# A change to a kernel

A Trainium2 kernel in raw Bass. Each change is traced through the code before it is run; then its result is given, and at the end why.

## The inputs

The reference program's inputs, by name, type and shape:

~~~text
L0_attn_x: float32 [8, 1024, 128]
L0_attn_prenorm_w: float32 [128]
L0_attn_postnorm_w: float32 [128]
L0_attn_in_proj_w: float32 [772, 128]
L0_attn_conv_w: float32 [512, 4]
L0_attn_conv_b: float32 [512]
L0_attn_dt_bias: float32 [4]
L0_attn_A_log: float32 [4]
L0_attn_D_param: float32 [4]
L0_attn_ssm_norm_w: float32 [256]
L0_attn_out_proj_w: float32 [128, 256]
L0_attn_gate_w: float32 [512, 128]
L0_attn_up_w: float32 [512, 128]
L0_attn_down_w: float32 [128, 512]
L0_ffn_W1: float32 [8, 128, 512]
L0_ffn_b1: float32 [8, 512]
L0_ffn_W2: float32 [8, 512, 128]
L0_ffn_b2: float32 [8, 128]
L0_ffn_Wg: float32 [128, 8]
L0_ffn_bg: float32 [8]
~~~

## The kernel

This version passes the check below. Parts that the changes do not touch are left out, as marked.

~~~python
from contextlib import ExitStack
import concourse.bass as bass
from concourse import mybir
F32 = mybir.dt.float32
I32 = mybir.dt.int32
ALU = mybir.AluOpType
EngineType = mybir.EngineType
ACT = mybir.ActivationFunctionType
AX = mybir.AxisListType.X
ds = bass.ds
P = 128
SEQS, SEQ = 8, 1024
TILES = SEQS * SEQ // P
NE, HID = 8, 512
HB = HID // P
GROUPS = 3
SIZES = ((16, 28, 20), (20, 28, 16))
FIRSTS = tuple(tuple(sum(s[:g]) for g in range(GROUPS)) for s in SIZES)
GT = max(max(s) for s in SIZES)
CALLS = 2 * GROUPS
SUB, SLOTS = 128, 256
TR = 4
GTILES = 4
# ... lines 24 to 27 left out
OUT = 8
SIZE = tuple(n for s in SIZES for n in s)
# ... lines 30 to 36 stand in the diff
QUADS = TILES // QT
CONV_DVE, CONV_PE = (0, 1, 2), 3
# ... lines 39 to 57 left out
WM_END = _at
class Steps:
    def __init__(self, eng, sem, tick=None):
        self.eng, self.sem, self.tick, self.base, self.n = eng, sem, tick, 0, 0
    def mark(self, ins):
        ins.then_inc(self.sem, 1)
        self.n += 1
    def link(self, ins):
        self.mark(ins)
        self.eng.wait_ge(self.sem, self.base + self.n)
        if self.tick is not None:
            self.eng.sem_inc(self.tick, 1)
    def enter(self, i, per):
        self.start, self.per = self.base + self.n, per
        self.base, self.n = self.start + i * per, 0
    def leave(self, turns):
        assert self.n == self.per, (self.n, self.per)
        self.base, self.n = self.start + turns * self.per, 0
def wait(eng, sem, value):
    if isinstance(value, int) and value <= 0:
        return
    eng.wait_ge(sem, value)
def bc(ap, n):
    return ap.unsqueeze(2).to_broadcast([ap.shape[0], ap.shape[1], n])
def rep(ap, n):
    return ap.unsqueeze(1).to_broadcast([ap.shape[0], n, ap.shape[1]])
def macaron(nc, x, cst, small, wmam, w1p, w2p, b2p, out):
    ctx = ExitStack()
    with ctx:
# ... lines 87 to 90 left out
        def sem(name):
            return ctx.enter_context(nc.semaphore(name))
# ... lines 93 to 97 left out
        X = sb("X", [P, TILES, P])
        CST = sb("CST", [P, C_END])
        SMALL = sb("SMALL", [P, SM_END])
        WMAM = sb("WMAM", [P, WM_END])
# ... lines 102 to 104 left out
        IDENT, TRI, LOW, UP, ONE, MINM = (CST[:, c:c + P] for c in (C_ID, C_TRI, C_LOW, C_UP, C_ONE, C_MIN))
        E8, JJ = CST[:, C_E8:C_E8 + NE], CST[:, C_J:C_J + NT]
        def sm(name):
            return SMALL[:, SM[name][0]:SM[name][1]]
        def wm(name):
            return WMAM[:, WM[name][0]:WM[name][1]]
        arena = sb("arena", [P, ARENA])
        used = {"f": 0, "m": 0}
        def at(which, shape):
            n = 1
            for s in shape:
                n *= s
            a = arena[:, used[which]:used[which] + n]
            used[which] += n
            assert used[which] <= ARENA
            if len(shape) == 2:
                a = a.rearrange("p (a b) -> p a b", a=shape[0])
# ... lines 122 to 136 stand in the diff
        st6 = sb("st6", [P, TILES, 6])
        mean = sb("mean", [P, TILES])
        rs2 = sb("rs2", [P, 2, TILES])
# ... lines 140 to 142 left out
        rb = sb("rb", [P, 12, GT])
        tb = sb("tb", [P, 8, NE])
        wtop = [sb(f"wtop{g}", [P, 2, GT]) for g in range(GROUPS)]
        pos = [sb(f"pos{g}", [P, 2, GT], I32) for g in range(GROUPS)]
        jf = sb("jf", [P, NT])
        eid = [sb(f"eid{g}", [P, NT], I32) for g in range(GROUPS)]
        DG = sb("DG", [P, 2, P])
        CW = sb("CW", [P, 4, P])
        WT = sb("WT", [P, P])
# ... lines 152 to 194 left out
        BANK = [ps(f"bank{i}") for i in range(8)]
        psT, psA, psB, psX, psR, psY, psS, psO = BANK
        psTr = [BANK[0], BANK[1]]
        psL = BANK[2]
        psC = BANK[3]
        psHid = [[BANK[2], BANK[3]], [BANK[4], BANK[5]]]
        psOut = [BANK[6], BANK[7]]
        s_cst, s_small, s_wmam, s_w1, s_out = (sem(n) for n in ("s_cst", "s_small", "s_wmam", "s_w1", "s_out"))
        s_x = [sem(f"s_x{i}") for i in range(2 * GROUPS)]
        s_zero = [sem(f"s_zero{g}") for g in range(GROUPS)]
        zero_ready = sem("zero_ready")
        pool_tick = sem("pool_tick")
        o_dve, o_pool = sem("o_dve"), sem("o_pool")
        rooted, xn_ready, xn_transposed, xnt_ready, logits_done = (
# ... lines 209 to 214 stand in the diff
        slots_turned, slots_ready, w1_ready, hidden_done, relu_act, relu_dve, rows_done, rows_ready = (
            sem(n) for n in ("slots_turned", "slots_ready", "w1_ready", "hidden_done", "relu_act", "relu_dve",
                             "rows_done", "rows_ready"))
        gathered_first = sem("gathered_first")
        gathered_mid = [sem(f"gathered_mid{q}") for q in range(GT // GTILES)]
        gathered_last = [sem(f"gathered_last{q}") for q in range(GT // GTILES)]
        combined = sem("combined")
        (m_un, m_unT, m_ut, m_ip, m_xr, m_z, m_sz, m_cvd, m_cvp, m_xc, m_va, m_ee, m_rd, m_da, m_col, m_c3, m_e3,
         m_sl, m_tx, m_r, m_xt, m_cm, m_ex, m_xd, m_xw, m_mt, m_y, m_st, m_s, m_u, m_gy, m_gt, m_gc, m_o, m_sq, m_seed,
         m_nw, m_h, m_hn, m_hT, m_ht, m_ga, m_up, m_sg, m_at, m_dn, m_xh, m_fx, m_set, m_sqh, m_alog, m_diag, m_wT,
         m_wt, m_fold, m_cw, m_hist) = (
            sem("m_" + n) for n in
            ("un unT ut ip xr z sz cvd cvp xc va ee rd da col c3 e3 sl tx r xt cm ex xd xw mt y st s u gy gt gc o sq seed"
             " nw h hn hT ht ga up sg at dn xh fx set sqh alog diag wT wt fold cw hist").split())
        block = ctx.enter_context(nc.Block())
# ... lines 230 to 235 stand in the diff
        DMAS = 16
        @block.sync
        def _(sp):
            def load_x(g):
                for h in range(2):
                    t = FIRSTS[0][g] + h * SIZES[0][g] // 2
                    tiles = slice(t, t + SIZES[0][g] // 2)
                    sp.dma_start(X[:, tiles, :], x_v[:, tiles, :]).then_inc(s_x[2 * g + h], DMAS)
            def fill(g):
                n = PAIRS[g] * SLOTS // P * P // ZERO
                sp.dma_start(xs[g].rearrange("(p a b) c -> p a (b c)", p=P, a=n), rep(zeros, n)
                             ).then_inc(s_zero[g], DMAS)
            load_x(0)
            sp.dma_start(CST[:, :], cst).then_inc(s_cst, DMAS)
            sp.dma_start(SMALL[:, :], small).then_inc(s_small, DMAS)
            load_x(1)
# ... lines 252 to 262 stand in the diff
                sp.dma_start(xt[r], xs[c][ds(j * SLOTS, SLOTS), :].rearrange("(a p) c -> p a c", p=P)
                             ).then_inc(slots_in[r], DMAS)
            def slots_store(c, j, r):
                sp.wait_ge(rows_ready, PAIR0[c] + j + 1)
                sp.dma_start(ys[c][ds(j * SLOTS, SLOTS), :].rearrange("(a p) c -> p a c", p=P), Yb[r]
                             ).then_inc(slots_out[r], DMAS)
            for f in range(2):
                for c in range(GROUPS * f, GROUPS * f + GROUPS):
                    if c % GROUPS == 0:
                        if f == 1:
                            sp.wait_ge(m_fx, QUADS)
                        sp.wait_ge(scattered[c], DMAS * 2 * SIZE[c])
# ... lines 275 to 280 left out
                    for u in range(TR):
                        if c % GROUPS < GROUPS - 1:
                            if u == 0:
                                sp.wait_ge(scattered[c + 1], DMAS * 2 * SIZE[c + 1])
                            slots_load(c + 1, u, u)
                        slots_store(c, PAIRS[c] - TR + u, u)
            for t in range(0, TILES, OUT):
                sp.wait_ge(combined, TILES + t + OUT)
                sp.dma_start(out_v[:, t:t + OUT, :], X[:, t:t + OUT, :]).then_inc(s_out, DMAS)
            sp.wait_ge(s_out, DMAS * TILES // OUT)
        @block.gpsimd
        def _(pool):
            own = Steps(pool, o_pool, pool_tick)
            pool.memset(zeros, 0.0).then_inc(zero_ready, 1)
# ... lines 295 to 301 stand in the diff
                    for w in range(2):
                        pool.indirect_dma_start(
                            out=xs[c], out_offset=bass.IndirectOffsetOnAxis(ap=pos[g][:, w, t:t + 1], axis=0),
                            in_=XN[:, BEGIN[c] + t, :], in_offset=None).then_inc(scattered[c], DMAS)
            def stored(c):
                for u in range(TR):
                    pool.wait_ge(slots_out[u], DMAS * PAIR0[c + 1] // TR)
            def fetch(c, t, rows, landed):
                for w in range(2):
                    pool.indirect_dma_start(
                        out=rows[:, w, :], out_offset=None, in_=ys[c],
# ... lines 313 to 319 stand in the diff
                    fetch(c, t, GB[0][:, t], gathered_first)
            def gather_mid(c):
                if c < GROUPS:
                    for g in range(GROUPS):
                        pool.wait_ge(s_zero[g], DMAS)
                stored(c)
                for t in range(SIZE[c]):
                    fetch(c, t, GB[1][:, t], gathered_mid[t // GTILES])
            def gather_last(c, q):
# ... lines 329 to 334 stand in the diff
                    fetch(c, t, last_rows(c, t), gathered_last[q])
            def hold(sem, value):
                if isinstance(value, int) and value <= 0:
                    return
                pool.wait_ge(sem, value)
                pool.sem_inc(pool_tick, 1)
            def softplus_a(k, u):
# ... lines 342 to 347 left out
                pool.tensor_tensor(VA, VA, V, ALU.subtract).then_inc(m_va, 1)
# ... lines 349 to 381 left out
            def residual(k, u):
                hold(m_hn, k + 1)
                hold(m_sqh, QT * k + QT)
                pool.tensor_tensor(HH[u], X[:, ds(QT * k, QT), :], HH[u], ALU.add).then_inc(m_xh, 1)
            def step(k, u, ahead, now, roots, back2):
# ... lines 387 to 399 left out
                if ahead:
                    softplus_b(k + 1, v)
                    decay(k + 1, v, 0)
                    decay(k + 1, v, 1)
# ... lines 404 to 412 stand in the diff
                        gather_last(c + 2, q)
                if f == 0:
# ... lines 415 to 426 left out
        def _(act):
            def normalise(c, m):
# ... lines 429 to 433 left out
                last.then_inc(xn_ready, 1)
            def copy_xn(c, m):
# ... lines 436 to 438 left out
                act.activation(xnT[q % 2], psTr[q % 2][:, :], ACT.Copy).then_inc(xnt_ready, 1)
            def route(c):
                n = SIZE[c]
                normalise(c, 0)
                normalise(c, 1)
                for m in range(n // GTILES):
# ... lines 445 to 458 stand in the diff
                wait(act, relu_act, free)
                wait(act, relu_dve, free)
                for a in range(2):
                    act.activation(w1c[2 * r + a], W1[:, ds(e[a], 1), :], ACT.Copy).then_inc(w1_ready, 1)
            def relu(c, j, r):
                par = r % 2
                act.wait_ge(hidden_done, 2 * (PAIR0[c] + j) + 1)
                for h in range(HB):
# ... lines 467 to 490 stand in the diff
                        slots_T(c, j + 1, (u + 1) % 2)
                    elif not last:
                        slots_T(c + 1, 0, 0)
                    relu(c, j, u)
                    if u == 0:
                        e = load_ids(EngineType.Activation, c, j + 3, 1)
                        weights(c, e, j + 3, 3)
                    elif not last:
                        if u == 1:
# ... lines 500 to 505 stand in the diff
                wait(act, m_cvp, k - 1)
                if u == 1:
                    act.activation(UT[1][:, 0:3], UT[0][:, QT * P:QT * P + 3], ACT.Copy)
                act.activation(UT[u][:, 3:515], psA[:, :], ACT.Copy, scale=sm("pre")).then_inc(m_ut, 1)
            def xr(k, u, b):
# ... lines 511 to 514 left out
                act.activation(XR[u][:, b, 3:515], (psB, psA)[b % 2][:, :], ACT.Copy).then_inc(m_xr, 1)
# ... lines 516 to 520 left out
            def xt_(k, i):
# ... lines 522 to 526 left out
                act.activation(XT[i % 2], psX[:, :], ACT.Copy).then_inc(m_xt, 1)
# ... lines 528 to 633 left out
                if ahead:
                    exp_r(n, 0)
# ... lines 636 to 648 stand in the diff
                    for k in range(-1, LATE + 1):
                        step(k, k % 2, True, k >= 0, k >= 1, k >= 2)
                    with act.Fori(0, (QUADS - 2 - LATE) // 2) as b:
# ... lines 652 to 657 left out
        def _(pe):
            pe.wait_ge(s_cst, DMAS)
            pe.wait_ge(s_small, DMAS)
            def turn_xn(c, m):
                q = QUAD0[c] + m
                pe.wait_ge(xn_ready, q + 1)
# ... lines 664 to 674 left out
            def route(c):
                quads = SIZE[c] // GTILES
                turn_xn(c, 0)
                for m in range(quads):
                    if m + 1 < quads:
                        turn_xn(c, m + 1)
                    logits(c, m)
                pe.wait_ge(chosen, c + 1)
                oh = R[4][:, 0:SIZE[c], :].rearrange("p a b -> p (a b)")
                pe.matmul(psC[:, 0:NE * SIZE[c]], UP, oh, start=True, stop=True)
                pe.matmul(psC[:, 256:256 + NE * SIZE[c]], ONE, oh, start=True, stop=True).then_inc(counted, 1)
            def turn(c, j, jj, r):
                par = r % 2
# ... lines 688 to 693 stand in the diff
                pe.wait_ge(slots_ready, PAIR0[c] + j + 1)
                for a in range(2):
                    pe.wait_ge(w1_ready, 2 * (PAIR0[c] + j) + a + 1)
                    for h in range(HB):
# ... lines 698 to 703 stand in the diff
                    for h in range(HB):
                        last = pe.matmul(psOut[par][:, a * P:(a + 1) * P],
                                         Hh[par][:, h, a * P:(a + 1) * P], W2[:, ds(e[a], 1), h, :],
# ... lines 707 to 729 stand in the diff
                        up_proj(c + 1, 0, 0)
# ... lines 731 to 745 stand in the diff
                wait(pe, m_sg, QT * (k - 3))
                wait(pe, m_sz, QT * k)
# ... lines 748 to 776 left out
            def decay(k, i):
# ... lines 778 to 784 left out
                R = (psR, psX)[i % 2]
# ... lines 786 to 947 left out
                    decay(n, 3)
# ... lines 949 to 955 stand in the diff
                    pe.wait_ge(s_w1, DMAS * 3)
                for g in range(GROUPS):
                    experts(GROUPS * f + g)
                if f == 0:
                    pe.wait_ge(m_set, 1)
                    pe.wait_ge(m_cw, 1)
# ... lines 962 to 972 left out
        def _(dve):
            own = Steps(dve, o_dve)
# ... lines 975 to 1001 left out
            def first_norm(g):
                for h in range(2):
# ... lines 1004 to 1075 stand in the diff
                for h in range(HB):
                    last = dve.tensor_scalar(Hh[par][:, h, P:2 * P], psHid[par][1][:, h * P:(h + 1) * P],
                                             w1c[2 * r + 1][:, HID + h:HID + h + 1], 0.0, ALU.add, ALU.max)
# ... lines 1079 to 1084 stand in the diff
                                             B2[:, ds(e[a], 1), :], ALU.add)
                last.then_inc(rows_ready, 1)
            def add_rows(c, rows_of, ts):
# ... lines 1088 to 1091 left out
                dve.wait_ge(o_dve, own.base + own.n)
                for t in ts:
                    xrow = X[:, BEGIN[c] + t, :]
                    dve.scalar_tensor_tensor(xrow, rows_of(t)[:, 1, :], wtop[c % GROUPS][:, 1, t:t + 1], xrow,
                                             ALU.mult, ALU.add).then_inc(combined, 1)
                if c < GROUPS:
                    dve.wait_ge(combined, BEGIN[c] + ts[-1] + 1)
                    stats(BEGIN[c] + ts[0], len(ts))
            def add_first(c, ts):
                dve.wait_ge(gathered_first, 2 * DMAS * (SIZE[0] if c == 0 else SIZE[0] + SIZE[GROUPS]))
                add_rows(c, lambda t: GB[0][:, t], ts)
            def add_mid(c, ts):
                for q in sorted({t // GTILES for t in ts}):
                    dve.wait_ge(gathered_mid[q], 2 * DMAS * GTILES * (c // GROUPS + 1))
                add_rows(c, lambda t: GB[1][:, t], ts)
            def add_last(c, q):
                dve.wait_ge(gathered_last[q], 2 * DMAS * GTILES * (c // GROUPS + 1))
# ... lines 1109 to 1113 left out
            def turn_of(c, j, jj, adds):
                last = c % GROUPS == GROUPS - 1
                e = load_ids(EngineType.DVE, c, j, 2)
                for u in range(2):
                    i = j + u
                    r = (i if isinstance(i, int) else u + adds) % TR
                    if not isinstance(i, int) or i + 1 < PAIRS[c]:
                        relu(c, i + 1, (r + 1) % TR)
                    elif not last:
                        relu(c + 1, 0, 0)
# ... lines 1124 to 1129 stand in the diff
                    if last and mid_tiles(c - 1, i):
                        add_mid(c - 1, mid_tiles(c - 1, i))
                    if c == GROUPS - 1 and i == 1:
                        norms_of(0, SIZE[0])
                    if c == GROUPS - 1 and i in (2, 3):
# ... lines 1135 to 1148 stand in the diff
                v, w = va2[:, :, t0:t0 + n], nw[:, :].rearrange("p (a b) -> p a b", a=2)[:, :, 0:n]
                link(dve.tensor_scalar(w[:, 0, :], v[:, 0, :], -LN_EPS, None, ALU.add))
                link(dve.scalar_tensor_tensor(v[:, 1, :], v[:, 0, :], RMS_EPS, w[:, 0, :], ALU.mult, ALU.add))
# ... lines 1152 to 1341 left out
            for f in range(2):
                if f == 0:
# ... lines 1344 to 1356 stand in the diff
                        link(dve.tensor_scalar(w, w, sm("ssm")[:, b:b + 1], None, ALU.mult))
                        link(dve.tensor_scalar(DG[:, b, :], IDENT, sm("dcol")[:, b:b + 1], None, ALU.mult))
                    for t in range(4):
                        w = 4 * CONV_PE + t
                        last = dve.tensor_scalar(CW[:, t, :], IDENT, sm("convw")[:, w:w + 1], None, ALU.mult)
# ... lines 1362 to 1367 stand in the diff
                if mid_tiles(GROUPS * f + 1, PAIRS[GROUPS * f + 2]):
                    add_mid(GROUPS * f + 1, mid_tiles(GROUPS * f + 1, PAIRS[GROUPS * f + 2]))
# ... lines 1370 to 1388 left out
def kernel(L0_attn_x, L0_attn_prenorm_w, L0_attn_postnorm_w, L0_attn_in_proj_w, L0_attn_conv_w, L0_attn_conv_b,
# ... lines 1390 to 1416 left out
    wmam = np.concatenate([
# ... lines 1418 to 1420 left out
        np.asarray(L0_attn_down_w).reshape(P, 4, P).transpose(2, 1, 0).reshape(P, 512)], axis=1)
# ... lines 1422 to 1435 left out
~~~

## The check

Each version is built for the chip and then run in the instruction-level simulator with its race detector on. The run must end, and the outputs must be finite and agree with the reference within bounds. A version can fail by a data race, a semaphore race, a deadlock, NaN or inf, wrong values, a read of memory that it has not written, or a refusal by the build. The simulator fills memory that was never written with NaN and refuses most reads of bytes that still belong to an earlier tile.

## Change 1, to the kernel above

~~~diff
--- before.py
+++ after.py
@@ -30,7 +30,8 @@
 BEGIN = tuple(t for s in FIRSTS for t in s)
 PAIRS = tuple((2 * n + NE - 1 + 1) // 2 for n in SIZE)
 PAIR0 = tuple(sum(PAIRS[:c]) for c in range(CALLS + 1))
-QUAD0 = tuple(sum(SIZE[:c]) // GTILES for c in range(CALLS + 1))
+QUAD0 = tuple(sum(n for d, n in enumerate(SIZE[:c]) if d % GROUPS != 2) // GTILES for c in range(CALLS + 1))
+RIDE0 = (0, SIZE[2] // 2, SIZE[2] // 2 + SIZE[5] // 2)
 NT = 2 * max(PAIRS)
 HEADS, HD = 4, 64
 QT = 4
@@ -122,15 +123,15 @@
             if len(shape) == 3:
                 a = a.rearrange("p (a b c) -> p a b c", a=shape[0], b=shape[1])
             return a
+        R = [at("f", [GT, NE]) for _ in range(8)]
+        jb = at("f", [NT, NE])
+        xnT = [at("f", [4 * P]) for _ in range(2)]
         XN = at("f", [TILES, P])
-        xnT = [at("f", [4 * P]) for _ in range(2)]
         w1c = [at("f", [HID + HB]) for _ in range(2 * TR)]
         xt = [at("f", [2, P]) for _ in range(TR)]
-        xT = [at("f", [SLOTS]) for _ in range(2)]
+        xT = [at("f", [2 * SLOTS]) for _ in range(2)]
         Hh = [at("f", [HB, SLOTS]) for _ in range(2)]
         Yb = [at("f", [2, P]) for _ in range(TR)]
-        R = [at("f", [GT, NE]) for _ in range(8)]
-        jb = at("f", [NT, NE])
         zeros = at("f", [ZERO])
         used["f"] -= ZERO
         GB = [XN.rearrange("p (a b) c -> p a b c", b=2), at("f", [GT, 2, P])]
@@ -209,6 +210,7 @@
             sem(n) for n in ("rooted", "xn_ready", "xn_transposed", "xnt_ready", "logits_done"))
         shifted, exped, chosen, counted, placed, gap_ready, gap_exped, tiles_known = (
             sem(n) for n in ("shifted", "exped", "chosen", "counted", "placed", "gap_ready", "gap_exped", "tiles_known"))
+        rider_xn, rider_logits = sem("rider_xn"), sem("rider_logits")
         scattered = [sem(f"scattered{c}") for c in range(CALLS)]
         slots_in = [sem(f"slots_in{i}") for i in range(TR)]
         slots_out = [sem(f"slots_out{i}") for i in range(TR)]
@@ -230,6 +232,17 @@
         def last_rows(c, t):
             return GR[:, t % (RING * GTILES)] if c < GROUPS else GB[0][:, t]
         FIRST = -1
+        def rider(c, j):
+            if c % GROUPS == 0 and isinstance(j, int) and 1 <= j <= SIZE[c + 2] // 2:
+                return j - 1
+            return None
+        def since(c, j):
+            f = c // GROUPS
+            if c % GROUPS == 2 or not isinstance(j, int):
+                return None
+            return j + (PAIRS[c - 1] if c % GROUPS == 1 else 0) - (SIZE[GROUPS * f + 2] // 2 + 1)
+        EXP_AT, GAP_AT, COUNT_AT = 3, 10, 10
+        LONG = tuple(-(-(SIZE[GROUPS * f + 2] // 2 + 20 - PAIRS[GROUPS * f]) // TR) for f in range(2))
         def load_ids(engine, c, j, n):
             return nc.values_load_multi_w_load_instructions(eid[c % GROUPS][0:1, ds(2 * j, 2 * n)], engines=[engine],
                                                             min_val=0, max_val=NE - 1)[1]
@@ -252,11 +265,11 @@
             sp.wait_ge(zero_ready, 1)
             fill(0)
             load_x(2)
+            sp.dma_start(WMAM[:, :], wmam).then_inc(s_wmam, DMAS)
             sp.dma_start(W1[:, :, :], w1p).then_inc(s_w1, DMAS)
             sp.dma_start(W2[:, :, :, :], w2p).then_inc(s_w1, DMAS)
             sp.dma_start(B2[:, :, :], b2p).then_inc(s_w1, DMAS)
             fill(1)
-            sp.dma_start(WMAM[:, :], wmam).then_inc(s_wmam, DMAS)
             fill(2)
             def slots_load(c, j, r):
                 wait(sp, slots_turned, PAIR0[c] + j - TR + 1)
@@ -295,7 +308,10 @@
             def scatter(c):
                 g = c % GROUPS
                 pool.wait_ge(placed, c + 1)
-                pool.wait_ge(xn_ready, QUAD0[c + 1])
+                if g == 2:
+                    pool.wait_ge(rider_xn, RIDE0[c // GROUPS + 1])
+                else:
+                    pool.wait_ge(xn_ready, QUAD0[c + 1])
                 if c < GROUPS:
                     pool.wait_ge(s_zero[c], DMAS)
                 for t in range(SIZE[c]):
@@ -313,7 +329,7 @@
                         in_offset=bass.IndirectOffsetOnAxis(ap=pos[c % GROUPS][:, w, t:t + 1], axis=0)
                     ).then_inc(landed, DMAS)
             def gather_first(c):
-                for d in range(c, c + GROUPS):
+                for d in range(c, c + 2):
                     pool.wait_ge(scattered[d], DMAS * 2 * SIZE[d])
                 stored(c)
                 for t in range(SIZE[c]):
@@ -329,6 +345,7 @@
                 if q == 0:
                     stored(c)
                     pool.wait_ge(combined, BEGIN[c] + TILES * (c // GROUPS))
+                    pool.wait_ge(scattered[c], DMAS * 2 * SIZE[c])
                 if c < GROUPS and q >= RING:
                     pool.wait_ge(combined, BEGIN[c] + GTILES * (q - RING + 1))
                 for t in range(GTILES * q, GTILES * (q + 1)):
@@ -404,9 +421,10 @@
                     decay(k + 1, v, 2)
             for f in range(2):
                 c = GROUPS * f
-                for g in range(GROUPS):
-                    scatter(c + g)
+                scatter(c)
+                scatter(c + 1)
                 gather_first(c)
+                scatter(c + 2)
                 gather_mid(c + 1)
                 if f == 1:
                     for q in range(SIZE[c + 2] // GTILES):
@@ -445,14 +463,23 @@
                     copy_xn(c, m)
                     if m + 2 < n // GTILES:
                         normalise(c, m + 2)
+                exp_all(c)
+                exp_gap(c)
+            def exp_all(c):
+                n = SIZE[c]
                 act.wait_ge(shifted, c + 1)
                 act.activation(R[1][:, 0:n, :], R[0][:, 0:n, :], ACT.Exp).then_inc(exped, 1)
+            def exp_gap(c):
+                n = SIZE[c]
                 act.wait_ge(gap_ready, c + 1)
                 act.activation(rb[:, 6, 0:n], rb[:, 5, 0:n], ACT.Exp).then_inc(gap_exped, 1)
             def slots_T(c, j, par):
+                width = SLOTS if rider(c, j) is None else 2 * SLOTS
                 act.wait_ge(slots_turned, PAIR0[c] + j + 1)
                 wait(act, hidden_done, 2 * (PAIR0[c] + j - 1))
-                act.activation(xT[par], psTr[par][:, 0:256], ACT.Copy).then_inc(slots_ready, 1)
+                if isinstance(j, int) and rider(c, j - 2) is not None:
+                    act.wait_ge(rider_logits, RIDE0[c // GROUPS] + rider(c, j - 2) + 1)
+                act.activation(xT[par][:, 0:width], psTr[par][:, 0:width], ACT.Copy).then_inc(slots_ready, 1)
             def weights(c, e, j, r):
                 free = PAIR0[c] + j - TR + 1
                 wait(act, hidden_done, 2 * free)
@@ -467,24 +494,37 @@
                     last = act.activation(Hh[par][:, h, 0:P], psHid[par][0][:, h * P:(h + 1) * P],
                                           ACT.Relu, bias=w1c[2 * r][:, HID + h:HID + h + 1])
                 last.then_inc(relu_act, 1)
+            def first_weights(c):
+                act.wait_ge(tiles_known, c + 1)
+                act.wait_ge(s_w1, DMAS * 3)
+                e = load_ids(EngineType.Activation, c, 0, 3)
+                for j in range(3):
+                    weights(c, e[2 * j:2 * j + 2], j, j)
+            def exps(c, j):
+                if since(c, j) == EXP_AT:
+                    exp_all(c - c % GROUPS + 2)
+                if since(c, j) == GAP_AT:
+                    exp_gap(c - c % GROUPS + 2)
+            def turn_of(c, jj):
+                for u in range(TR):
+                    j = TR * jj + u
+                    slots_T(c, j + 1, (u + 1) % 2)
+                    relu(c, j, u)
+                    if u % 2 == 0:
+                        e = load_ids(EngineType.Activation, c, j + 3, 2)
+                    weights(c, e[2 * (u % 2):2 * (u % 2) + 2], j + 3, (u + 3) % TR)
+                    exps(c, j)
             def experts(c):
                 first, last = c % GROUPS == 0, c % GROUPS == GROUPS - 1
-                act.wait_ge(tiles_known, c + 1)
-                act.wait_ge(s_w1, DMAS * 3)
+                turns = PAIRS[c] // TR - 1
+                long = (turns, LONG[c // GROUPS], 0)[c % GROUPS]
                 if first:
-                    e = load_ids(EngineType.Activation, c, 0, 3)
-                    weights(c, e[0:2], 0, 0)
                     slots_T(c, 0, 0)
-                    weights(c, e[2:4], 1, 1)
-                    weights(c, e[4:6], 2, 2)
-                with act.Fori(0, PAIRS[c] // TR - 1) as jj:
-                    for u in range(TR):
-                        j = TR * jj + u
-                        slots_T(c, j + 1, (u + 1) % 2)
-                        relu(c, j, u)
-                        if u % 2 == 0:
-                            e = load_ids(EngineType.Activation, c, j + 3, 2)
-                        weights(c, e[2 * (u % 2):2 * (u % 2) + 2], j + 3, (u + 3) % TR)
+                for jj in range(long):
+                    turn_of(c, jj)
+                if long < turns:
+                    with act.Fori(long, turns) as jj:
+                        turn_of(c, jj)
                 for u in range(TR):
                     j = PAIRS[c] - TR + u
                     if u < TR - 1:
@@ -500,6 +540,7 @@
                             act.wait_ge(tiles_known, c + 2)
                             e = load_ids(EngineType.Activation, c + 1, 0, 3)
                         weights(c + 1, e[2 * u - 2:2 * u], u - 1, u - 1)
+                    exps(c, j)
             def un_T(k, u):
                 act.wait_ge(m_unT, k + 1)
                 wait(act, m_z, QT * (k - 1))
@@ -636,13 +677,14 @@
             act.wait_ge(s_small, DMAS)
             act.activation(ANEG[:, :], sm("alog"), ACT.Exp).then_inc(m_alog, 1)
             for f in range(2):
-                for g in range(GROUPS):
+                for g in range(2):
                     route(GROUPS * f + g)
                 if f == 0:
                     act.wait_ge(m_wT, 1)
-                    act.activation(WT[:, :], psX[:, 0:P], ACT.Copy).then_inc(m_wt, 1)
+                    act.activation(WT[:, :], psY[:, 0:P], ACT.Copy).then_inc(m_wt, 1)
                     act.wait_ge(m_fold, 1)
-                    act.activation(CW[:, :, :].rearrange("p t c -> p (t c)"), psR[:, :], ACT.Copy).then_inc(m_cw, 1)
+                    act.activation(CW[:, :, :].rearrange("p t c -> p (t c)"), psO[:, :], ACT.Copy).then_inc(m_cw, 1)
+                first_weights(GROUPS * f)
                 for g in range(GROUPS):
                     experts(GROUPS * f + g)
                 if f == 0:
@@ -688,6 +730,12 @@
                 pe.wait_ge(slots_in[r], DMAS * (PAIR0[c] // TR + jj + 1))
                 for a in range(2):
                     last = pe.transpose(psTr[par][:, a * P:(a + 1) * P], xt[r][:, a, :], IDENT)
+                i = rider(c, j)
+                if i is not None:
+                    pe.wait_ge(rider_xn, RIDE0[c // GROUPS] + i + 1)
+                    for a in range(2):
+                        last = pe.transpose(psTr[par][:, SLOTS + a * P:SLOTS + (a + 1) * P],
+                                            XN[:, BEGIN[c + 2] + 2 * i + a, :], IDENT)
                 last.then_inc(slots_turned, 1)
             def up_proj(c, j, r):
                 par = r % 2
@@ -698,6 +746,19 @@
                         last = pe.matmul(psHid[par][a][:, h * P:(h + 1) * P], w1c[2 * r + a][:, h * P:(h + 1) * P],
                                          xT[par][:, a * P:(a + 1) * P], start=True, stop=True)
                     last.then_inc(hidden_done, 1)
+                if rider(c, j) is not None:
+                    wait(pe, rows_ready, PAIR0[c] + j - 1)
+                    for a in range(2):
+                        last = pe.matmul(psOut[par][:, SLOTS + a * NE:SLOTS + (a + 1) * NE],
+                                         xT[par][:, SLOTS + a * P:SLOTS + (a + 1) * P], sm("wg"), start=True, stop=True)
+                    last.then_inc(rider_logits, 1)
+                if since(c, j) in (COUNT_AT, COUNT_AT + 1):
+                    d = c - c % GROUPS + 2
+                    oh = R[4][:, 0:SIZE[d], :].rearrange("p a b -> p (a b)")
+                    wait(pe, rows_ready, PAIR0[c] + j - 1)
+                    pe.wait_ge(chosen, d + 1)
+                    pe.matmul(psOut[par][:, SLOTS:SLOTS + NE * SIZE[d]], (UP, ONE)[since(c, j) - COUNT_AT], oh,
+                              start=True, stop=True)
             def down_proj(c, e, j, par):
                 for a in range(2):
                     pe.wait_ge((relu_act, relu_dve)[a], PAIR0[c] + j + 1)
@@ -707,23 +768,30 @@
                                          start=(h == 0), stop=(h == HB - 1))
                 last.then_inc(rows_done, 1)
                 wait(pe, rows_ready, PAIR0[c] + j)
+            def turn_of(c, jj):
+                for u in range(TR):
+                    j = TR * jj + u
+                    up_proj(c, j + 1, (u + 1) % TR)
+                    if u % 2 == 0:
+                        e = load_ids(EngineType.PE, c, j, 2)
+                    turn(c, j + 2, jj + (u + 2) // TR, (u + 2) % TR)
+                    down_proj(c, e[2 * (u % 2):2 * (u % 2) + 2], j, u % 2)
             def experts(c):
                 first, last = c % GROUPS == 0, c % GROUPS == GROUPS - 1
-                pe.wait_ge(tiles_known, GROUPS * (c // GROUPS + 1))
+                turns = PAIRS[c] // TR - 1
+                long = (turns, LONG[c // GROUPS], 0)[c % GROUPS]
                 if first:
+                    pe.wait_ge(tiles_known, c + 2)
                     turn(c, 0, 0, 0)
                     up_proj(c, 0, 0)
                     turn(c, 1, 0, 1)
-                with pe.Fori(0, PAIRS[c] // TR - 1) as jj:
-                    for u in range(TR):
-                        j = TR * jj + u
-                        up_proj(c, j + 1, (u + 1) % TR)
-                        if u % 2 == 0:
-                            e = load_ids(EngineType.PE, c, j, 2)
-                        turn(c, j + 2, jj + (u + 2) // TR, (u + 2) % TR)
-                        down_proj(c, e[2 * (u % 2):2 * (u % 2) + 2], j, u % 2)
+                for jj in range(long):
+                    turn_of(c, jj)
+                if long < turns:
+                    with pe.Fori(long, turns) as jj:
+                        turn_of(c, jj)
                 for u in range(TR):
-                    j, turns = PAIRS[c] - TR + u, PAIRS[c] // TR
+                    j = PAIRS[c] - TR + u
                     if u < TR - 1:
                         up_proj(c, j + 1, u + 1)
                     elif not last:
@@ -731,15 +799,15 @@
                     if u % 2 == 0:
                         e = load_ids(EngineType.PE, c, j, 2)
                     if u < TR - 2:
-                        turn(c, j + 2, turns - 1, u + 2)
+                        turn(c, j + 2, turns, u + 2)
                     elif not last:
                         turn(c + 1, u + 2 - TR, 0, u + 2 - TR)
                     down_proj(c, e[2 * (u % 2):2 * (u % 2) + 2], j, u % 2)
             def fold():
                 pe.wait_ge(m_diag, 1)
-                pe.transpose(psX[:, 0:P], wm("wx")[:, CONV_PE * P:(CONV_PE + 1) * P], IDENT).then_inc(m_wT, 1)
+                pe.transpose(psY[:, 0:P], wm("wx")[:, CONV_PE * P:(CONV_PE + 1) * P], IDENT).then_inc(m_wT, 1)
                 pe.wait_ge(m_wt, 1)
-                pe.matmul(psR[:, :], WT[:, :], CW[:, :, :].rearrange("p t c -> p (t c)"), start=True, stop=True
+                pe.matmul(psO[:, :], WT[:, :], CW[:, :, :].rearrange("p t c -> p (t c)"), start=True, stop=True
                           ).then_inc(m_fold, 1)
             def turn_un(k):
                 pe.wait_ge(m_un, k + 1)
@@ -949,7 +1017,7 @@
             for f in range(2):
                 if f == 1:
                     pe.wait_ge(m_fx, QUADS)
-                for g in range(GROUPS):
+                for g in range(2):
                     route(GROUPS * f + g)
                 if f == 0:
                     fold()
@@ -1004,72 +1072,120 @@
                     dve.wait_ge(s_x[2 * g + h], DMAS)
                     stats(FIRSTS[0][g] + h * SIZES[0][g] // 2, SIZES[0][g] // 2)
                 layer_norm(FIRSTS[0][g], SIZES[0][g], 1)
-            def route(c):
+            def chain(c, part):
                 g, n = c % GROUPS, SIZE[c]
                 nt = 2 * PAIRS[c]
                 L, Pr, T, O1, A, O2, C0, C1 = (r[:, 0:n, :] for r in R)
                 row = lambda i: rb[:, i, 0:n]
+                counts, before = T, Pr
+                if g < 2:
+                    counts = psC[:, 256:256 + NE * n].rearrange("p (a b) -> p a b", b=NE)
+                    before = psC[:, 0:NE * n].rearrange("p (a b) -> p a b", b=NE)
+                steps = [d for d in (1, 2, 4, 8, 16) if d < n]
+                shift = [(C0, C1)[i % 2] for i in range(len(steps) + 1)]
+                tot, num, inc, inc2, base = (tb[:, i, :] for i in range(5))
+                nti = tb[:, 5, :].bitcast(I32)
+                if part == 0:
+                    link(dve.tensor_reduce(row(0), L, AX, ALU.max))
+                    dve.tensor_tensor(L, L, bc(row(0), NE), ALU.subtract).then_inc(shifted, 1)
+                if part == 1:
+                    dve.wait_ge(exped, c + 1)
+                    link(dve.tensor_reduce(row(1), Pr, AX, ALU.add))
+                    link(dve.reciprocal(row(2), row(1)))
+                    link(dve.tensor_tensor(Pr, Pr, bc(row(2), NE), ALU.mult))
+                    link(dve.tensor_reduce(row(3), Pr, AX, ALU.max))
+                if part == 2:
+                    link(dve.tensor_tensor(T, Pr, bc(row(3), NE), ALU.is_equal))
+                    link(dve.tensor_tensor(T, T, rep(E8, n), ALU.mult))
+                    link(dve.tensor_reduce(row(7), T, AX, ALU.min))
+                    link(dve.tensor_tensor(O1, rep(E8, n), bc(row(7), NE), ALU.is_equal))
+                if part == 3:
+                    link(dve.scalar_tensor_tensor(A, O1, -2.0, Pr, ALU.mult, ALU.add))
+                    link(dve.tensor_reduce(row(4), A, AX, ALU.max))
+                    link(dve.tensor_tensor(T, A, bc(row(4), NE), ALU.is_equal))
+                    link(dve.tensor_tensor(T, T, rep(E8, n), ALU.mult))
+                if part == 4:
+                    link(dve.tensor_reduce(row(7), T, AX, ALU.min))
+                    link(dve.tensor_tensor(O2, rep(E8, n), bc(row(7), NE), ALU.is_equal))
+                    dve.tensor_tensor(row(5), row(4), row(3), ALU.subtract).then_inc(gap_ready, 1)
+                    dve.tensor_tensor(A, O1, O2, ALU.add).then_inc(chosen, 1)
+                if part == 5:
+                    dve.wait_ge(gap_exped, c + 1)
+                    link(dve.tensor_scalar(row(8), row(6), 1.0, None, ALU.add))
+                    link(dve.reciprocal(row(9), row(8)))
+                    link(dve.tensor_scalar(wtop[g][:, 0, 0:n], row(9), 0.5, None, ALU.mult))
+                    link(dve.tensor_tensor(wtop[g][:, 1, 0:n], wtop[g][:, 0, 0:n], row(6), ALU.mult))
+                if part == 6:
+                    link(dve.tensor_copy(C0, counts))
+                if part in (7, 8):
+                    for i, d in enumerate(steps):
+                        if (i >= 3) == (part == 8):
+                            a, b = shift[i], shift[i + 1]
+                            own.mark(dve.tensor_copy(b[:, 0:d, :], a[:, 0:d, :]))
+                            link(dve.tensor_tensor(b[:, d:n, :], a[:, d:n, :], a[:, 0:n - d, :], ALU.add))
+                a = shift[-1]
+                if part == 9:
+                    link(dve.tensor_scalar(tot, a[:, n - 1, :], float(SUB - 1), None, ALU.add))
+                    link(dve.tensor_copy(nti, tot))
+                    link(dve.tensor_single_scalar(nti, nti, SUB.bit_length() - 1, ALU.arith_shift_right))
+                    link(dve.tensor_copy(num, nti))
+                    link(dve.tensor_copy(inc, num))
+                if part == 10:
+                    own.mark(dve.tensor_copy(inc2[:, 0:1], inc[:, 0:1]))
+                    link(dve.tensor_tensor(inc2[:, 1:NE], inc[:, 1:NE], inc[:, 0:NE - 1], ALU.add))
+                    own.mark(dve.tensor_copy(inc[:, 0:2], inc2[:, 0:2]))
+                    link(dve.tensor_tensor(inc[:, 2:NE], inc2[:, 2:NE], inc2[:, 0:NE - 2], ALU.add))
+                    own.mark(dve.tensor_copy(inc2[:, 0:4], inc[:, 0:4]))
+                    link(dve.tensor_tensor(inc2[:, 4:NE], inc[:, 4:NE], inc[:, 0:NE - 4], ALU.add))
+                    link(dve.tensor_tensor(base, inc2, num, ALU.subtract))
+                    link(dve.tensor_scalar(base, base, float(SUB), None, ALU.mult))
+                if part == 11:
+                    link(dve.tensor_tensor(L, a, counts, ALU.subtract))
+                    link(dve.tensor_tensor(L, L, before, ALU.add))
+                    link(dve.tensor_tensor(L, L, rep(base, n), ALU.add))
+                if part == 12:
+                    link(dve.tensor_tensor(T, O1, L, ALU.mult))
+                    link(dve.tensor_reduce(row(10), T, AX, ALU.add))
+                    link(dve.tensor_tensor(T, O2, L, ALU.mult))
+                    link(dve.tensor_reduce(row(11), T, AX, ALU.add))
+                    dve.tensor_copy(pos[g][:, :, 0:n], rb[:, 10:12, 0:n]).then_inc(placed, 1)
+                if part == 13:
+                    link(dve.tensor_tensor(jb[:, 0:nt, :], bc(JJ[:, 0:nt], NE), rep(inc2, nt), ALU.is_ge))
+                    link(dve.tensor_reduce(jf[:, 0:nt], jb[:, 0:nt, :], AX, ALU.add))
+                    link(dve.tensor_scalar(jf[:, 0:nt], jf[:, 0:nt], float(NE - 1), None, ALU.min))
+                    dve.tensor_copy(eid[g][:, 0:nt], jf[:, 0:nt]).then_inc(tiles_known, 1)
+            def route(c):
+                n = SIZE[c]
                 dve.wait_ge(s_cst, DMAS)
                 dve.wait_ge(s_small, DMAS)
                 dve.wait_ge(logits_done, QUAD0[c + 1])
-                link(dve.tensor_tensor(L, psL[:, 0:n * NE].rearrange("p (a b) -> p a b", b=NE), rep(sm("bg"), n), ALU.add))
-                link(dve.tensor_reduce(row(0), L, AX, ALU.max))
-                dve.tensor_tensor(L, L, bc(row(0), NE), ALU.subtract).then_inc(shifted, 1)
-                dve.wait_ge(exped, c + 1)
-                link(dve.tensor_reduce(row(1), Pr, AX, ALU.add))
-                link(dve.reciprocal(row(2), row(1)))
-                link(dve.tensor_tensor(Pr, Pr, bc(row(2), NE), ALU.mult))
-                for w, (src, oh) in enumerate(((Pr, O1), (A, O2))):
-                    link(dve.tensor_reduce(row(3 + w), src, AX, ALU.max))
-                    link(dve.tensor_tensor(T, src, bc(row(3 + w), NE), ALU.is_equal))
-                    link(dve.tensor_tensor(T, T, rep(E8, n), ALU.mult))
-                    link(dve.tensor_reduce(row(7), T, AX, ALU.min))
-                    link(dve.tensor_tensor(oh, rep(E8, n), bc(row(7), NE), ALU.is_equal))
-                    if w == 0:
-                        link(dve.scalar_tensor_tensor(A, oh, -2.0, Pr, ALU.mult, ALU.add))
-                dve.tensor_tensor(row(5), row(4), row(3), ALU.subtract).then_inc(gap_ready, 1)
-                dve.tensor_tensor(A, O1, O2, ALU.add).then_inc(chosen, 1)
-                dve.wait_ge(gap_exped, c + 1)
-                link(dve.tensor_scalar(row(8), row(6), 1.0, None, ALU.add))
-                link(dve.reciprocal(row(9), row(8)))
-                link(dve.tensor_scalar(wtop[g][:, 0, 0:n], row(9), 0.5, None, ALU.mult))
-                link(dve.tensor_tensor(wtop[g][:, 1, 0:n], wtop[g][:, 0, 0:n], row(6), ALU.mult))
+                link(dve.tensor_tensor(R[0][:, 0:n, :], psL[:, 0:n * NE].rearrange("p (a b) -> p a b", b=NE),
+                                       rep(sm("bg"), n), ALU.add))
+                for part in range(6):
+                    chain(c, part)
                 dve.wait_ge(counted, c + 1)
-                cnt = psC[:, 256:256 + NE * n].rearrange("p (a b) -> p a b", b=NE)
-                link(dve.tensor_copy(C0, cnt))
-                a, b = C0, C1
-                s = 1
-                while s < n:
-                    own.mark(dve.tensor_copy(b[:, 0:s, :], a[:, 0:s, :]))
-                    link(dve.tensor_tensor(b[:, s:n, :], a[:, s:n, :], a[:, 0:n - s, :], ALU.add))
-                    a, b = b, a
-                    s *= 2
-                tot, num, inc, inc2, base = (tb[:, i, :] for i in range(5))
-                nti = tb[:, 5, :].bitcast(I32)
-                link(dve.tensor_scalar(tot, a[:, n - 1, :], float(SUB - 1), None, ALU.add))
-                link(dve.tensor_copy(nti, tot))
-                link(dve.tensor_single_scalar(nti, nti, SUB.bit_length() - 1, ALU.arith_shift_right))
-                link(dve.tensor_copy(num, nti))
-                link(dve.tensor_copy(inc, num))
-                s = 1
-                while s < NE:
-                    own.mark(dve.tensor_copy(inc2[:, 0:s], inc[:, 0:s]))
-                    link(dve.tensor_tensor(inc2[:, s:NE], inc[:, s:NE], inc[:, 0:NE - s], ALU.add))
-                    inc, inc2 = inc2, inc
-                    s *= 2
-                link(dve.tensor_tensor(base, inc, num, ALU.subtract))
-                link(dve.tensor_scalar(base, base, float(SUB), None, ALU.mult))
-                link(dve.tensor_tensor(L, a, cnt, ALU.subtract))
-                link(dve.tensor_tensor(L, L, psC[:, 0:NE * n].rearrange("p (a b) -> p a b", b=NE), ALU.add))
-                link(dve.tensor_tensor(L, L, rep(base, n), ALU.add))
-                for w, oh in enumerate((O1, O2)):
-                    link(dve.tensor_tensor(T, oh, L, ALU.mult))
-                    link(dve.tensor_reduce(row(10 + w), T, AX, ALU.add))
-                dve.tensor_copy(pos[g][:, :, 0:n], rb[:, 10:12, 0:n]).then_inc(placed, 1)
-                link(dve.tensor_tensor(jb[:, 0:nt, :], bc(JJ[:, 0:nt], NE), rep(inc, nt), ALU.is_ge))
-                link(dve.tensor_reduce(jf[:, 0:nt], jb[:, 0:nt, :], AX, ALU.add))
-                link(dve.tensor_scalar(jf[:, 0:nt], jf[:, 0:nt], float(NE - 1), None, ALU.min))
-                dve.tensor_copy(eid[g][:, 0:nt], jf[:, 0:nt]).then_inc(tiles_known, 1)
+                for part in range(6, 14):
+                    chain(c, part)
+            def ride(c, i):
+                for t in (2 * i, 2 * i + 1):
+                    x = BEGIN[c + 2] + t
+                    last = dve.tensor_scalar(XN[:, x, :], X[:, x, :], mean[:, x:x + 1], rs2[:, 0, x:x + 1],
+                                             ALU.subtract, ALU.mult)
+                last.then_inc(rider_xn, 1)
+            def chain_at(c, j):
+                d, p = c - c % GROUPS + 2, since(c, j)
+                if p is None or p < 0:
+                    return
+                if p == 0:
+                    dve.wait_ge(o_dve, own.base + own.n)
+                    chain(d, 0)
+                if p in (4, 5, 6, 7):
+                    chain(d, p - 3)
+                if p == 11:
+                    chain(d, 5)
+                    chain(d, 6)
+                if 12 <= p <= 18:
+                    chain(d, p - 5)
             def relu(c, j, r):
                 par = r % 2
                 dve.wait_ge(hidden_done, 2 * (PAIR0[c] + j) + 2)
@@ -1079,6 +1195,15 @@
                 last.then_inc(relu_dve, 1)
             def rows(c, e, j, jj, r):
                 dve.wait_ge(rows_done, PAIR0[c] + j + 1)
+                i = rider(c, j)
+                if i is not None:
+                    own.mark(dve.tensor_tensor(R[0][:, 2 * i:2 * i + 2, :],
+                                               psOut[r % 2][:, SLOTS:SLOTS + 2 * NE].rearrange("p (a b) -> p a b", b=NE),
+                                               rep(sm("bg"), 2), ALU.add))
+                if since(c, j) in (COUNT_AT, COUNT_AT + 1):
+                    n = SIZE[c - c % GROUPS + 2]
+                    link(dve.tensor_copy(R[(1, 2)[since(c, j) - COUNT_AT]][:, 0:n, :],
+                                         psOut[r % 2][:, SLOTS:SLOTS + NE * n].rearrange("p (a b) -> p a b", b=NE)))
                 wait(dve, slots_out[r], DMAS * (PAIR0[c] // TR + jj))
                 for a in range(2):
                     last = dve.tensor_tensor(Yb[r][:, a:a + 1, :], psOut[r % 2][:, a * P:(a + 1) * P].unsqueeze(1),
@@ -1124,6 +1249,9 @@
                     rows(c, e[2 * u:2 * u + 2], i, jj, r)
                     if not isinstance(i, int):
                         continue
+                    if c % GROUPS == 0 and i + 3 < SIZE[c + 2] // 2:
+                        ride(c, i + 3)
+                    chain_at(c, i)
                     if c % GROUPS == 1 and i >= PAIRS[c] - 8:
                         n, m = SIZE[c - 1], i - (PAIRS[c] - 8)
                         add_first(c - 1, list(range(n * m // 8, n * (m + 1) // 8)))
@@ -1135,14 +1263,17 @@
                         norms_root(0, SIZE[0], i - 2)
             def experts(c):
                 if c % GROUPS == 0:
+                    for i in range(3):
+                        ride(c, i)
                     dve.wait_ge(tiles_known, c + 1)
                     relu(c, 0, 0)
-                plain = (PAIRS[c] // TR - 1, PAIRS[c] // TR - 2, 0)[c % GROUPS]
-                if plain:
-                    with dve.Fori(0, plain) as jj:
+                if c % GROUPS == 1:
+                    for j in range(0, TR * LONG[c // GROUPS], 2):
+                        turn_of(c, j, j // TR, 0)
+                    with dve.Fori(LONG[c // GROUPS], PAIRS[c] // TR - 2) as jj:
                         turn_of(c, TR * jj, jj, 0)
                         turn_of(c, TR * jj + 2, jj, 2)
-                for j in range(TR * plain, PAIRS[c], 2):
+                for j in range(PAIRS[c] - 2 * TR if c % GROUPS == 1 else 0, PAIRS[c], 2):
                     turn_of(c, j, j // TR, 0)
             def norms_of(t0, n):
                 moments(t0, n)
@@ -1344,13 +1475,6 @@
                     first_norm(0)
                     first_norm(1)
                     route(0)
-                    first_norm(2)
-                    route(1)
-                    route(2)
-                else:
-                    for g in range(GROUPS):
-                        route(GROUPS + g)
-                if f == 0:
                     dve.wait_ge(s_wmam, DMAS)
                     for b in range(2):
                         w = wm("wout")[:, b * P:(b + 1) * P]
@@ -1362,6 +1486,11 @@
                     last.then_inc(m_diag, 1)
                     dve.wait_ge(m_alog, 1)
                     dve.tensor_scalar(ANEG[:, :], ANEG[:, :], -1.0, None, ALU.mult).then_inc(m_set, 1)
+                    first_norm(2)
+                    route(1)
+                else:
+                    route(3)
+                    route(4)
                 dve.wait_ge(s_w1, DMAS * 3)
                 for g in range(GROUPS):
                     experts(GROUPS * f + g)
~~~

### Trace

1. Hunks in order.
- `QUAD0` skips groups with `d % GROUPS == 2`; `RIDE0` is added.
- The arena moves `R`, `jb`, `xnT` ahead of `XN`; `xT` doubles.
- Semaphores `rider_xn` and `rider_logits`, helpers `rider` and `since`, and `LONG` are added.
- SP issues `WMAM` earlier.
- Pool: scatter's wait, `gather_first` over two groups, `scatter(c + 2)` after it, an extra wait in `gather_last`.
- ACT: `exp_all`/`exp_gap` split out, wider `slots_T`, `first_weights`, unrolled turns; fold copies from `psY`, `psO`.
- PE: rider transposes in `psTr` 256:512, rider logits and counts in `psOut` 256 up, fold banks, one `tiles_known` wait.
- DVE: `chain` parts, `ride`, `chain_at`, new copies in `rows`, new unrolling, fold setup before `route(1)`.

2. Constants. SIZE = 16, 28, 20, 20, 28, 16; PAIRS = 20, 32, 24, 24, 32, 20. `QUAD0` = 0, 4, 11, 11, 16, 23, 23. `RIDE0` = 0, 10, 18. `LONG` = ceil(10/4) = 3 and ceil(4/4) = 1. `since` is j-11 for c=0, j+9 for c=1, j-9 for c=3, j+15 for c=4. ACT route increments `xn_ready` 4, 7, 5, 7 times, so scatter's thresholds 4, 11, 16, 23 are all reached.

3. Arena. New offsets in floats: `R` 0..1792, `jb` to 2304, `xnT` to 3328, `XN` to 11520, `w1c` to 15648, `xt` to 16672, `xT` to 17696, `Hh` to 19744, `Yb` to 20768, `GB[1]` to 27936. The growth is 512 floats. `ARENA` and the "m" buffers are in left-out lines, so neither the assert nor that overlay can be closed from print. `R` and `jb` go dead in call 1, which makes the arena's start an early-free place.

4. Can `gather_first` overwrite rider source rows? `GB[0]` is `XN` viewed in pairs. Call 0 gathers 16 tiles, XN 0..31; the rider group starts at 44. Call 3 gathers 20, XN 0..39; its rider group starts at 48. The sources it does cover belong to c and c+1, held by `for d in range(c, c + 2)`. Disjoint.

5. Rider supply. DVE runs `ride` 0, 1, 2 first, then `ride(c, i + 3)` after rows i. PE's `turn(c, j)` stands in iteration j-2 and needs `rider_xn` ≥ RIDE0+j. Trip j=1 has 3 ready. For j=4, ride 3 follows rows(0), whose down projection PE has already issued when it reaches `turn(c, 4)` in iteration 2. The last is ride 9, after rows(6), giving 10; call 3 ends at 18. `scatter(2)` and `scatter(5)` ask for exactly 10 and 18.

6. Does `xT` get overwritten under a rider matmul? `hidden_done` is raised before the rider matmuls, so it does not cover them. `slots_T` for j adds `rider_logits` ≥ RIDE0+rider(j-2)+1. At j=3 that is 1, the logits of j=1; at j=12 it is 10. ACT's `slots_T(j+1)` depends on PE's `up_proj(j-1)`, which depends on rows(j-3), for which ACT's relu has already been issued. No cycle.

7. `psOut`. The rider writes columns 256:272, counts 256:416 or 256:384, inside 512. `wait(pe, rows_ready, PAIR0[c] + j - 1)` means rows(j-2), the last reader of the same parity, is done. At call 1, j=1 it is 20, so call 0's j=19 has left bank 7. The later down projection has `start=(h == 0)`: the Trainium skill (PSUM page) says this clears bits over the bank, not data, so rider values stay. No accumulation is open in that bank when the rider starts. `rows_done` sits on a later PE matmul, and matmuls complete in order, so DVE reads finished logits.

8. First use of bank 7: `up_proj(0, 1)` has a zero threshold on `rows_ready`. Could ACT still be copying the fold from `psO`? PE first passes `slots_ready` and `w1_ready`, both raised by ACT instructions after the `m_cw` copy in its strict FIFO. Closed. `psY` is bank 5; PE holds `m_wt` before going on. The old `psX` is bank 3, `psC`, which DVE may still be reading for call 1; the move avoids that collision.

9. `tiles_known` on PE is now c+2. Banks 2 and 3 become `psHid[0]`; with 2 (then 5) reached, DVE has finished `psC` of the second routed call. What about `eid[2]`? ACT's `act.wait_ge(tiles_known, c + 2)` in call 1's tail precedes weights for call 2, and PE's `up_proj(c + 1, 0, 0)` waits `w1_ready`. DVE calls `relu(c + 1, 0, 0)` before its own load, so its `hidden_done` wait carries the same order.

10. Chain schedule. p=0 runs part 0, 4..7 run 1..4, 11 runs 5 and 6, 12..18 run 7..13: each once. Group 2: part 0 at call 0 j=11 (last rider row is j=10), part 4 at j=18, counts at call 1 j=1 and 2, part 13 at j=9, below 12 unrolled. Group 5: part 0 at call 3 j=9, counts at 19 and 20, part 13 at call 4 j=3, the last unrolled. Rider rows are marked on `o_dve`, and p=0 waits for that count.

11. Exponentials. ACT's `exp_all(2)` comes at call 0 j=14, after DVE's p=0 at 11, and DVE needs it at 15. `exp_gap(2)` is at call 1 j=1, DVE needs it at j=2. For f=1 they fall at 12/13 and 19/20. `shifted`, `exped`, `gap_ready`, `chosen` run 1, 2, 3 and 4, 5, 6 in call order.

12. Counts. UP goes to `R[1]`, ONE to `R[2]`; chain names `before = Pr`, `counts = T`. Is either overwritten first? Pr is last used in part 3, T in part 4; T is written again in part 12, after part 11 read it. Prefix steps: n=20 gives five, result C1; n=16 gives four, result C0; `shift[-1]` picks right. The NE scan ends in `inc2`, used by base and part 13. Values match the old loop.

13. Loops. DVE call 1: 0..11 unrolled, Fori(3, 6) = 12..23, then 24..31; call 4: 0..3, 4..23, 24..31. PE and ACT: long turns then Fori up to 7, tail from 28. PE's `turns` is one less and passed bare, so the `slots_in` threshold is unchanged. Symbolic j gives None in `rider` and `since`, so no marks enter the Fori.

14. Pool and SP. SP needs `scattered[2]` in call 1's tail, j=28; Pool needs `placed` ≥ 3 (j=8) and call 0 stored, both earlier. `gather_mid(1)` follows. No circular wait. `ride` reads `mean` and `rs2[:, 0]`; their producers lie in left-out lines, with `first_norm(2)` ahead of `route(1)` and its linked waits.

15. Weighing. No fault was met in the printed lines. The riskiest new access is the rider write in `psOut[par]` beside the old rows, closed by `wait(pe, rows_ready, PAIR0[c] + j - 1)`; next is `xT`, closed by the `rider_logits` wait. What stays open is the unseen arena limit and the overlay with the "m" buffers, where a refusal or race would come from. The forecast is a pass.

Verdict before the run: it passes the check (chance of passing: 77 in 100).

### Result

The version deadlocked.

~~~text
DeadlockException: Deadlock detected!
simulate(): machine quiescent with 27 timeline(s) still parked — deadlock:
  core 0 I-16657: parked on SemWait { wait: SyncWait { sync_type: semaphore, id: 125, ant_name: Some("chosen"), wait_mode: sem_ge_imm, wait_value: Some(5), wait_reg: None }, receive_overhead_ns: 29 }
  core 0 I-27249: parked on SemWait { wait: SyncWait { sync_type: semaphore, id: 126, ant_name: Some("counted"), wait_mode: sem_ge_imm, wait_value: Some(4), wait_reg: None }, receive_overhead_ns: 7 }
[cut]
~~~

## Trying a fix

The message shows one wait for `chosen` ≥ 5 and one for `counted` ≥ 4; the rest is cut. The second is DVE in `route(3)`, at `dve.wait_ge(counted, c + 1)`. The first is PE in `route(4)`. PE raises `counted` once per `route`. The change made PE route only two groups per pass and sent groups 2 and 5 through `psOut`, where the count matmuls raise nothing. `counted` is therefore 1, 2, 3, 4 after calls 0, 1, 3, 4. PE's increment for call 3 brings it to 3, while DVE asks for 4. PE has gone on to call 4, whose `chosen` DVE cannot raise. The threshold must skip one rider group per earlier pass, `c + 1 - c // GROUPS`. `chain` raises the other numbered semaphores for riders too; `QUAD0` already skips them.

~~~diff
--- before.py
+++ after.py
@@ -1164,5 +1164,5 @@
                 for part in range(6):
                     chain(c, part)
-                dve.wait_ge(counted, c + 1)
+                dve.wait_ge(counted, c + 1 - c // GROUPS)
                 for part in range(6, 14):
                     chain(c, part)
~~~

The waits become 1, 2, 3, 4 for calls 0, 1, 3, 4, exactly what PE supplies. Each later increment needs a `chosen` that DVE raises after the wait, so no count arrives early. No space or new access is added. The first pass ran through, but the second pass, with group 5 and its unrolling at other trips, was never reached, and final values were never compared. Those hidden parts hold most of the risk; a pass is more likely. Chance of passing: 80 in 100.

The patched version passed the check.

The run confirms that the lower `counted` threshold ends the deadlock and that the second pass gives right values; the patched version was not run on a chip. The patch cures the fault and gives up no overlap or order. The forecast's "was never reached" is false of the second pass: DVE was parked inside `route(3)`, which belongs to it. "`chain` raises the other numbered semaphores" is too wide: ACT raises `exped` and `gap_exped`.

## Why change 1 failed

That follows from `dve.wait_ge(counted, c + 1)`, an absolute threshold. Before the change `for g in range(GROUPS)` sent every call through PE's `route`, so index and count agreed. Call 2's own count data needs no such signal: `rows_done` on a later PE matmul orders it. A chip would hang too (not run): the Trainium skill's page on debugging hangs lists unsatisfiable semaphore waits among the usual causes.

The trace in hindsight. Step 11 is where the check was missed. It says "`shifted`, `exped`, `gap_ready`, `chosen` run 1, 2, 3 and 4, 5, 6 in call order" and leaves out `counted`, the handshake whose supply the move reduced while its threshold stayed at `c + 1`. Step 2 recounted `xn_ready`, and step 12 followed the counts of groups 2 and 5 as data only.

The printed code shows the gap. The old `pe.matmul(psC[:, 256:256 + NE * SIZE[c]], ONE, oh, ...)` ends in `.then_inc(counted, 1)`, and the new one in `up_proj` ends at `start=True, stop=True)`. Step 14's "No circular wait" covered Pool and SP only, and step 15's claim that no fault was met in the printed lines is false. So is its sentence that a refusal or race would come from the arena limit or the overlay, as all that stays open: a deadlock from printed lines was still open. The offsets of `since` in step 2 and the order of parts in step 10 hold, and the patched version rests on them.

To carry over. When a change takes some calls out of a routine that increments cumulative semaphores, list every increment in that routine and recount each one against the absolute thresholds (`c + 1`) of the calls that remain, the second pass included.
